# Re-timing of the pipelined graph loop (late input loads, Scalar and Vector side jobs) and reordering of the second layer's first projections

A Trainium2 kernel in raw Bass, reviewed for correctness before it was run.

## The reference

~~~python
import numpy as np
import jax
import jax.numpy as jnp
def _softmax(x, axis=-1):
    return jax.nn.softmax(x, axis=axis)
def _gelu(x):
    return jax.nn.gelu(x, approximate=True)
def _silu(x):
    return jax.nn.silu(x)
def _sigmoid(x):
    return jax.nn.sigmoid(x)
def _layernorm(x, axis=-1, eps=1e-05):
    m = jnp.mean(x, axis=axis, keepdims=True)
    v = jnp.var(x, axis=axis, keepdims=True)
    return (x - m) / jnp.sqrt(v + eps)
def _scatter_add(tgt, idx, src, axis=0):
    return tgt.at[idx].add(src)
def _segment_sum(src, seg, n):
    return jax.ops.segment_sum(src, seg, n)
kernel_name = 'mk_adj_resnorm_d2_adj_r2_c0cbb4'
def setup_inputs(seed: int=0):
    np.random.seed(seed)
    _w = jnp.asarray
    def _rec_inputs():
        import jax
        import jax.numpy as jnp
        _gk = jax.random.key(seed)
        x = -0.006082 + 1.001 * jax.random.normal(jax.random.fold_in(_gk, 1), (64, 128, 64), jnp.float32)
        _a = jax.random.bernoulli(jax.random.fold_in(_gk, 2), 0.125, (64, 128, 128))
        _a = jnp.logical_or(_a, jnp.swapaxes(_a, -1, -2))
        _a = jnp.logical_or(_a, jnp.eye(128, dtype=bool))
        _af = _a.astype(jnp.float32)
        _af = _af * jax.random.uniform(jax.random.fold_in(_gk, 3), (64, 128, 128), jnp.float32, 0.05, 4.42607)
        adj = _af
        return (x, adj)
    x, adj = _rec_inputs()
    def _L0_gnn_setup():
        import jax, jax.numpy as jnp
        import numpy as np
        key = jax.random.key(seed)
        ks = jax.random.split(key, 6)
        B, N, F, H, O = (2, 256, 64, 192, 64)
        x = jax.random.normal(ks[0], (B, N, F), dtype=jnp.float32)
        adj = jax.random.normal(ks[1], (B, N, N), dtype=jnp.float32)
        W1 = jax.random.normal(ks[2], (2 * F, H), dtype=jnp.float32) * (1.0 / np.sqrt(2 * F))
        b1 = jax.random.normal(ks[3], (H,), dtype=jnp.float32) * 0.02
        W2 = jax.random.normal(ks[4], (H, O), dtype=jnp.float32) * (1.0 / np.sqrt(H))
        b2 = jax.random.normal(ks[5], (O,), dtype=jnp.float32) * 0.02
        return {'x': x, 'adj': adj, 'W1': W1, 'b1': b1, 'W2': W2, 'b2': b2}
    _L0_gnn_all = _L0_gnn_setup()
    _L0_gnn_in = {k: v for k, v in _L0_gnn_all.items() if k in ('W1', 'b1', 'W2', 'b2')}
    del _L0_gnn_all
    def _L1_gnn_setup():
        import jax, jax.numpy as jnp
        import numpy as np
        B, L, C, OUT = (32, 512, 64, 64)
        BN_EPS = 1e-05
        key = jax.random.key(seed)
        kH, kA, kW = jax.random.split(key, 3)
        H = jax.random.normal(kH, (B, L, C), dtype=jnp.float32)
        A = jax.random.uniform(kA, (B, L, L), dtype=jnp.float32)
        gamma = jnp.ones((C,), jnp.float32)
        beta = jnp.zeros((C,), jnp.float32)
        W = jax.random.normal(kW, (C, OUT), dtype=jnp.float32) * 0.05
        b = jnp.zeros((OUT,), jnp.float32)
        return {'H': H, 'A': A, 'gamma': gamma, 'beta': beta, 'W': W, 'b': b}
    _L1_gnn_all = _L1_gnn_setup()
    _L1_gnn_in = {k: v for k, v in _L1_gnn_all.items() if k in ('gamma', 'beta', 'W', 'b')}
    del _L1_gnn_all
    return {'x': x, 'adj': adj, 'L0_gnn_W1': _L0_gnn_in['W1'], 'L0_gnn_b1': _L0_gnn_in['b1'], 'L0_gnn_W2': _L0_gnn_in['W2'], 'L0_gnn_b2': _L0_gnn_in['b2'], 'L1_gnn_gamma': _L1_gnn_in['gamma'], 'L1_gnn_beta': _L1_gnn_in['beta'], 'L1_gnn_W': _L1_gnn_in['W'], 'L1_gnn_b': _L1_gnn_in['b']}
def reference(x, adj, L0_gnn_W1, L0_gnn_b1, L0_gnn_W2, L0_gnn_b2, L1_gnn_gamma, L1_gnn_beta, L1_gnn_W, L1_gnn_b):
    import jax
    import jax.numpy as jnp
    def _L0_gnn_ref(x, adj, W1, b1, W2, b2):
        import jax, jax.numpy as jnp
        import numpy as np
        F = x.shape[-1]
        mask = (adj > 0.0).astype(x.dtype)
        W1a, W1b = (W1[:F], W1[F:])
        xj_proj = x @ W1a
        diff = x[:, :, None, :] - x[:, None, :, :]
        h = jax.nn.relu(xj_proj[:, :, None, :] + diff @ W1b + b1)
        hm = jnp.einsum('bjkh,bjk->bjh', h, mask)
        deg = jnp.sum(mask, axis=-1)
        return hm @ W2 + deg[..., None] * b2
    def _L1_gnn_ref(H, A, gamma, beta, W, b):
        import jax, jax.numpy as jnp
        import numpy as np
        B, L, C, OUT = (32, 512, 64, 64)
        BN_EPS = 1e-05
        batch, l, c = H.shape
        Hf = H.reshape(batch * l, c)
        mean = Hf.mean(axis=0)
        var = jnp.mean((Hf - mean) ** 2, axis=0)
        Hn = ((Hf - mean) * jax.lax.rsqrt(var + BN_EPS) * gamma + beta).reshape(batch, l, c)
        d = A.sum(axis=2)
        A_norm = jnp.sqrt(d)[:, :, None] * A * jax.lax.rsqrt(d)[:, None, :]
        A_hat = jnp.eye(l, dtype=A.dtype) - A_norm
        X = Hn @ W + b
        out = jnp.einsum('bij,bjo->bio', A_hat, X)
        return jax.nn.leaky_relu(out, negative_slope=0.01)
    x = _layernorm(x + _L0_gnn_ref(x, adj, L0_gnn_W1, L0_gnn_b1, L0_gnn_W2, L0_gnn_b2), axis=-1)
    x = _layernorm(x + _L1_gnn_ref(x, adj, L1_gnn_gamma, L1_gnn_beta, L1_gnn_W, L1_gnn_b), axis=-1)
    return x
_drawn_inputs = setup_inputs
def setup_inputs(seed=0):
    import zlib
    import numpy as np
    out = dict(_drawn_inputs(seed))
    spreads = {'L1_gnn_gamma': (1.0, 0.2), 'L1_gnn_beta': (0.0, 0.1), 'L1_gnn_b': (0.0, 0.1)}
    factors = {'L0_gnn_b1': 6.339, 'L0_gnn_b2': 8.0}
    for name, (base, spread) in spreads.items():
        noise = np.random.default_rng([zlib.crc32(name.encode()), seed]).standard_normal(out[name].shape)
        drawn = base * np.exp(spread * noise) if base else spread * noise
        out[name] = jnp.asarray(drawn.astype(out[name].dtype))
    for name, factor in factors.items():
        out[name] = (out[name] * factor).astype(out[name].dtype)
    return out
~~~

## The kernel before

This version passed the check below.

Parts that the change does not touch are left out, as marked.

~~~python
import concourse.bass as bass
from concourse import mybir
from contextlib import ExitStack
def gnn_kernel(nc, x, adj, W1, b1, W2, b2, gamma, beta, W, bvec, out):
    f32, bf16 = mybir.dt.float32, mybir.dt.bfloat16
    ALU, ACT, AX = mybir.AluOpType, mybir.ActivationFunctionType, mybir.AxisListType
    NB, N, F = x.shape
    H = W1.shape[1]
    EPS = 1e-5
    HU = 4
    UNITS = H // HU
    SETS = 8
    C1, HQ = 3, 2
    HH = H // 2
    HALF_UNITS = UNITS // 2
    PARTS = 3
    PROWS, QROWS = PARTS, PARTS * HU
    QP0 = PROWS * SETS
    BANKS = 4
    LAG = 4
    RING = 4
    BIG = float(2 ** 60)
    PAIRS = NB // 2
    EU = UNITS // 2
    WLOADS, QSTORES = SETS, C1
    assert UNITS == SETS * C1 * HQ and N == 128 and 2 * F == 128
    ctx = ExitStack()
    with ctx:
        def sb(name, shape, dt=f32):
            return ctx.enter_context(nc.sbuf_tensor(name, shape, dt))
        def sem(name):
            return ctx.enter_context(nc.semaphore(name))
        GB = 8
        GROUPS = NB // GB
# ... lines 35 to 39 left out
        at_less = sb("at_less", [128, N])
        x_all = sb("x_all", [128, NB, F])
        x1t_all = sb("x1t_all", [128, PAIRS, N])
        a_in = [sb(f"a_in{i}", [128, N]) for i in range(2)]
# ... lines 44 to 80 left out
        w2_sb = sb("w2_sb", [HH, 2, F])
        lw = sb("lw", [128, F])
        lb_row = sb("lb_row", [1, F])
        gb = sb("gb", [128, 2])
        havg = sb("havg", [128, 128])
        hdif = sb("hdif", [128, 128])
# ... lines 87 to 102 left out
        d_bank = [ctx.enter_context(nc.psum_tensor(f"d_bank{i}", [128, 512], f32)) for i in range(BANKS)]
        s_bank = [ctx.enter_context(nc.psum_tensor(f"s_bank{i}", [128, 512], f32)) for i in range(2)]
        bx = ctx.enter_context(nc.psum_tensor("bx", [128, 512], f32))
        by = ctx.enter_context(nc.psum_tensor("by", [128, 512], f32))
        x_bank = [d_bank[0], d_bank[1], s_bank[0], s_bank[1]]
        a_bank = [d_bank[2], d_bank[3], bx, by]
        q_dram = [nc.dram_tensor(f"q_scratch{i}", (SETS, HU, PARTS, C1, HQ * N), f32, kind="Internal").ap()
                  for i in range(2)]
        p_dram = [nc.dram_tensor(f"p_scratch{i}", (PARTS, HH, HQ * N), f32, kind="Internal").ap()
                  for i in range(2)]
        w1_in, w2_in, b_in, l1_in, x_all_in = (sem(n) for n in ("w1_in", "w2_in", "b_in", "l1_in", "x_all_in"))
        a_loaded, x_loaded = [sem(f"a_loaded{i}") for i in range(2)], sem("x_loaded")
        pool_step, dve_step, act_setup = sem("pool_step"), sem("dve_step"), sem("act_setup")
# ... lines 116 to 136 left out
        stats_made, bn_ready, bn_comb, wbn_ready, e_psum = sem("stats_made"), sem("bn_ready"), sem("bn_comb"), sem("wbn_ready"), sem("e_psum")
        shift_ready, e_ready = sem("shift_ready"), sem("e_ready")
        rs_ready, less_ready, at_scaled = sem("rs_ready"), sem("less_ready"), sem("at_scaled")
        nsd_made = sem("nsd_made")
# ... lines 141 to 151 left out
            with eng.Fori(1, PAIRS - 1) as pair:
                program(2 * pair, 0, False, False)
                program(2 * pair + 1, 1, False, False)
            program(NB - 2, 0, False, False, True)
            program(NB - 1, 1, False, True, True)
        @block.sync
        def _(sp):
            sp.dma_start(x_in[:, :, :], x[0:2].rearrange("b j f -> j b f")).then_inc(x_loaded, 16)
            w1_v = W1.rearrange("(t f) h -> f t h", t=2)
            sp.dma_start(w_raw[0:F], w1_v).then_inc(w1_in, 16)
            sp.dma_start(w_raw[F:128], w1_v).then_inc(w1_in, 16)
            sp.dma_start(b1_row[:, :], b1.rearrange("(a h) -> a h", a=1)).then_inc(b_in, 16)
            sp.dma_start(a_in[0][:, :], adj[0]).then_inc(a_loaded[0], 16)
            sp.dma_start(b2_row[:, :], b2.rearrange("(a h) -> a h", a=1)).then_inc(b_in, 16)
            sp.dma_start(a_in[1][:, :], adj[1]).then_inc(a_loaded[1], 16)
            sp.dma_start(w2_sb[:, :, :], W2.rearrange("(t h) o -> h t o", t=2)).then_inc(w2_in, 16)
            def value(v):
                if isinstance(v, int):
                    return v
                reg = sp.alloc_register()
                sp.reg_mov(reg, v)
                return sp.snap(reg, donate=True)
            def counts(n):
                return {"parts": value(n + 1), "wq_before": value(16 * WLOADS * (n - 1)),
                        "mv_before": value(16 * (n - 1)), "d_before": value(EU * (n - 1)),
                        "q_stored": value(16 * QSTORES * (n + 1)), "p_stored": value(16 * (n + 1))}
            def operands(cnt, par, first_use):
                sp.wait_ge(tq_split, cnt["parts"])
                if not first_use:
                    sp.wait_ge(wq_loaded, cnt["wq_before"])
                    sp.wait_ge(mv_loaded, cnt["mv_before"])
                for c1 in range(C1):
                    sp.dma_start(q_dram[par][:, :, :, c1].rearrange("s h i k -> (s h) i k"),
                                 tparts[par][c1:HH:C1, :, 1].rearrange("p i q k -> p i (q k)")).then_inc(q_stored, 16)
                sp.wait_ge(tp_split, cnt["parts"])
                sp.dma_start(p_dram[par].rearrange("i t k -> t i k"),
                             tparts[par][:, :, 0].rearrange("p i q k -> p i (q k)")).then_inc(p_stored, 16)
                if first_use:
                    sp.wait_ge(wq_init[par], C1)
                    sp.wait_ge(mv_init[par], 1)
                else:
                    sp.wait_ge(d_for_dve, cnt["d_before"])
                sp.wait_ge(q_stored, cnt["q_stored"])
                for s in range(SETS):
                    sp.dma_start(wq[par][QP0 + s:QP0 + SETS * QROWS:SETS, :, s].rearrange("r c q k -> r c (q k)"),
                                 q_dram[par][s].rearrange("h i c k -> (h i) c k")).then_inc(wq_loaded, 16)
                sp.wait_ge(p_stored, cnt["p_stored"])
                sp.dma_start(mv[par][0:QP0].rearrange("p h c q k -> p (h c q k)"),
                             p_dram[par].rearrange("i (s m) k -> (i s) (m k)", s=SETS)).then_inc(mv_loaded, 16)
            operands(counts(0), 0, True)
            sp.dma_start(x_all[:, :, :], x.rearrange("b j f -> j b f")).then_inc(x_all_in, 16)
            for i in range(2):
                rows = slice(F * i, F * i + F)
                sp.dma_start(lw[rows], W).then_inc(l1_in, 16)
                sp.dma_start(gb[rows, 0:1], gamma.rearrange("(c a) -> c a", a=1)).then_inc(l1_in, 16)
                sp.dma_start(gb[rows, 1:2], beta.rearrange("(c a) -> c a", a=1)).then_inc(l1_in, 16)
            sp.dma_start(lb_row[:, :], bvec.rearrange("(a h) -> a h", a=1)).then_inc(l1_in, 16)
            def graph(b, par, first, last, last_pair=False):
                ahead, done, pairs_done = value(b + 2), value(b + 1), value(b // 2 + 1)
                cnt = counts(b + 1)
                if not last_pair:
                    sp.wait_ge(at_psum, done)
                    sp.wait_ge(d_done, done)
                    sp.dma_start(a_in[par][:, :], adj[bass.ds(ahead, 1)].rearrange("a j k -> (a j) k"))\
                        .then_inc(a_loaded[par], 16)
                if par == 0 and not last_pair:
                    sp.wait_ge(xt_psum, pairs_done)
                    sp.dma_start(x_in[:, :, :], x[bass.ds(ahead, 2)].rearrange("b j f -> j b f"))\
                        .then_inc(x_loaded, 16)
                if not last:
                    operands(cnt, 1 - par, first)
            graphs(sp, graph)
            for g in range(GROUPS):
                sp.wait_ge(yf_ready, g + 1)
                sp.dma_start(out[GB * g:GB * g + GB].rearrange("b j o -> j b o"), x_all[:, GB * g:GB * g + GB])\
                    .then_inc(out_stored, 16)
            sp.wait_ge(out_stored, 16 * GROUPS)
        @block.gpsimd
        def _(pool):
            steps = [0]
            def link(ins):
                steps[0] += 1
                ins.then_inc(pool_step, 1)
                pool.wait_ge(pool_step, steps[0])
            link(nc.gpsimd.memset(ident[:, :], 0.0))
            nc.gpsimd.affine_select(out=ident[:, :], in_=ident[:, :], compare_op=ALU.not_equal, fill=1.0,
                                    base=0, pattern=[[-1, 128]], channel_multiplier=1).then_inc(ident_ready, 1)
            link(nc.gpsimd.memset(pat_w[:, :], 0.0))
            for i in range(PROWS):
                link(nc.gpsimd.affine_select(out=pat_w[:, :], in_=pat_w[:, :], compare_op=ALU.not_equal, fill=1.0,
                                             base=-SETS * i, pattern=[[-1, SETS]], channel_multiplier=1))
            rows = SETS * PARTS
            link(nc.gpsimd.memset(pat_m[:, :], 1.0))
            link(nc.gpsimd.affine_select(out=pat_m[:, :], in_=pat_m[:, :], compare_op=ALU.is_ge, fill=0.0,
                                         base=-QP0, pattern=[[-rows, HU]], channel_multiplier=1))
            nc.gpsimd.affine_select(out=pat_m[:, :], in_=pat_m[:, :], compare_op=ALU.is_ge, fill=0.0,
                                    base=QP0 + rows - 1, pattern=[[rows, HU]], channel_multiplier=-1)\
                .then_inc(pats_ready, 1)
            for i in range(2):
                nc.gpsimd.memset(qn[i][:, PARTS], 1.0).then_inc(qn_ones, 1)
            nc.gpsimd.memset(eps[:, :], EPS).then_inc(pow_consts, 1)
            nc.gpsimd.memset(half_down[:, :], -0.5).then_inc(pow_consts, 1)
            def split_t(n, par):
                for t in (1, 0):
                    pool.wait_ge(t_copied, 2 * n + 2 - t)
                    for i in range(1, PARTS):
                        part = tparts[par][:, i, t].rearrange("p q k -> p (q k)")
                        before = tparts[par][:, i - 1, t].rearrange("p q k -> p (q k)")
                        if i == 2:
                            pool.wait_ge(t_step, 2 * n + (1 if t else 2))
                        nc.gpsimd.tensor_tensor(part, before, hi(before)[:, 1::2], ALU.subtract)\
                            .then_inc(t_step if i == 1 else tq_split if t else tp_split, 1)
            def split_q(n, par):
                pool.wait_ge(pq_copied, n + 1)
                nc.gpsimd.tensor_tensor(pn[par][:, :], pn[par][:, :], b1_all[:, :], ALU.add).then_inc(q_step, 1)
                for i in range(1, PARTS):
                    t = qn[par]
                    if i == 2:
                        pool.wait_ge(q_step, 2 * n + 2)
                    nc.gpsimd.tensor_tensor(t[:, i], t[:, i - 1], hi(t[:, i - 1])[:, 1::2], ALU.subtract)\
                        .then_inc(q_step if i == 1 else q_split, 1)
            def degree_power(n, par):
# ... lines 274 to 303 left out
            split_q(0, 0)
            def graph(b, par, first, last, last_pair=False):
                if not last:
                    split_t(b + 1, 1 - par)
                    degree_power(b + 1, 1 - par)
                if not first:
                    finish_hm(b - 1, 1 - par, isinstance(b, int) and b == 1)
                if not last:
                    subtract_identity(b + 1)
                if not first:
                    rstd(b - 1)
                if not last:
                    split_q(b + 1, 1 - par)
                if par == 0 and not first:
                    keep_x1(b)
            def keep_x1(b):
                pool.wait_ge(x1_ready, b)
                pool_copy = nc.gpsimd.tensor_copy(x_all[:, bass.ds(b - 2, 2)], x1[:, :, :])
                pool_copy.then_inc(x1_kept, 1)
            graphs(pool, graph)
# ... lines 324 to 328 left out
            def add_x(g):
                pool.wait_ge(zl_ready, g + 1)
                if g == 0:
                    pool.wait_ge(x1_kept, PAIRS)
                nc.gpsimd.tensor_tensor(x_all[:, GB * g:GB * g + GB], zz[g], x_all[:, GB * g:GB * g + GB], ALU.add)\
                    .then_inc(y2_ready, 1)
            def scale_shift(g):
# ... lines 336 to 350 left out
        def _(act):
# ... lines 352 to 382 left out
                act.wait_ge(rs_ready, n + 1)
                nc.scalar.activation(at_all[:, bass.ds(n, 1)].rearrange("p a k -> p (a k)"), at_less[:, :],
                                     ACT.Identity, scale=rs_now[par][:, 0:1]).then_inc(at_scaled, 1)
            def copy_pq(n, par, first_use):
                act.wait_ge(pq_psum, n + 1)
                if not first_use:
                    act.wait_ge(contracted, UNITS * (n - 1))
                    act.wait_ge(hm_ready, n - 1)
                nc.scalar.activation(pn[par][:, :], bx[:, 0:H], ACT.Copy)
                nc.scalar.activation(qn[par][:, 0], bx[:, H:2 * H], ACT.Copy).then_inc(pq_copied, 1)
            def copy_sums(b, par, half, first_use):
                act.wait_ge(contracted, UNITS * b + HALF_UNITS * (half + 1))
                if not first_use and half == 0:
                    act.wait_ge(hm_ready, b - 1)
                nc.scalar.activation(sums[par][:, half].rearrange("p i h -> p (i h)"),
                                     s_bank[half][:, 0:(PARTS + 1) * HH], ACT.Copy).then_inc(s_copied, 1)
            def copy_hmt(o, first_use):
                act.wait_ge(hmt_psum, o + 1)
                if not first_use:
                    act.wait_ge(l0_psum, o)
                nc.scalar.activation(hm_t[:, :, :].rearrange("p t k -> p (t k)"), by[0:HH, 0:2 * N], ACT.Copy)\
                    .then_inc(hmt_copied, 1)
            def copy_x1t(pair):
                act.wait_ge(x1t_psum, pair + 1)
                nc.scalar.activation(x1t_all[:, bass.ds(pair, 1)].rearrange("p a k -> p (a k)"), by[:, 0:N], ACT.Copy)\
                    .then_inc(x1t_copied, 1)
            act.wait_ge(pats_ready, 1)
            fill_mv(0)
            copy_xt(0)
            copy_at(0, True)
            fill_wq(0, 1)
            act.wait_ge(bias_t_ready, 1)
            copy_t_q(0, 0, True)
            copy_t_p(0)
            copy_pq(0, 0, True)
            fill_wq(0, 2)
            fill_mv(1)
            fill_wq(1, 2)
            nc.scalar.preload_act_table(ACT.Sigmoid)
            def graph(b, par, first, last, last_pair=False):
                for v in range(EU):
                    act.wait_ge(d_for_act, EU * b + v + 1)
                    if not (first and v < RING):
                        act.wait_ge(contracted, UNITS * b + 2 * (v - RING) + 1)
                    nc.scalar.activation(ind_a[v % RING][:, :], d_bank[2 * v % BANKS][:, :], ACT.Sigmoid, scale=BIG)\
                        .then_inc(act_ind, 1)
                    if v == 0 and not last:
                        copy_t_q(b + 1, 1 - par, first)
                    if v == 1 and not last:
                        copy_t_p(1 - par)
                    if v == 3 and not first:
                        copy_sums(b - 1, 1 - par, 1, True)
                    if v == 5 and not last:
                        copy_at(b + 1, False)
                    if v == 9 and first:
                        scale_at(0, 0)
                    if v == 21 and not last:
                        scale_at(b + 1, 1 - par)
                    if v == 11 and not first:
                        copy_hmt(b - 1, isinstance(b, int) and b == 1)
                    if v == 14:
                        copy_sums(b, par, 0, isinstance(b, int) and b < 2)
                    if v == 17 and not last:
                        copy_pq(b + 1, 1 - par, first)
                    if v == 19 and par == 0 and not last_pair:
                        copy_xt(b // 2 + 1)
                    if v == 23 and par == 0 and not first:
                        copy_x1t(b // 2 - 1)
            graphs(act, graph)
            copy_sums(NB - 1, 1, 1, True)
            copy_hmt(NB - 1, False)
            copy_x1t(PAIRS - 1)
            def copy_xe(g):
                act.wait_ge(xw_psum, g + 1)
                nc.scalar.activation(xe[g].rearrange("p b f -> p (b f)"), x_bank[g % 4][:, :], ACT.Copy)\
                    .then_inc(xe_ready, 1)
            def normalise(g):
                act.wait_ge(g_ready, g + 1)
                for k in range(GB):
                    y = x_all[:, GB * g + k]
                    ins = nc.scalar.activation(y, y, ACT.Identity, bias=g_shift[g % 2][:, k:k + 1],
                                               scale=g_scale[g % 2][:, k:k + 1])
                ins.then_inc(yf_ready, 1)
            AHEAD = 5
            for g in range(AHEAD):
                copy_xe(g)
            for g in range(GROUPS):
                if g + AHEAD < GROUPS:
                    copy_xe(g + AHEAD)
                normalise(g)
        @block.vector
        def _(dve):
            steps = [0]
            def link(ins):
                steps[0] += 1
                ins.then_inc(dve_step, 1)
                dve.wait_ge(dve_step, steps[0])
            nc.vector.memset(ones[:, :], 1.0)
            nc.vector.memset(ones_bf[:, :], 1.0)
            for i in range(2):
                nc.vector.memset(w_nat[i][:, :, :], 0.0)
                nc.vector.memset(w_t[i][:, :, :, :], 0.0)
            link(nc.vector.memset(w_bn[:, :, :], 0.0))
# ... lines 486 to 506 left out
            def weights(i):
                rows = slice(F * i, F * i + F)
                for t in range(2):
                    reorder(w_t[i][rows, t], w_diff[rows, t])
                nc.vector.tensor_copy(w_nat[i][rows, 0], w_sign[rows, 0])
                return nc.vector.tensor_copy(w_nat[i][rows, 1], w_raw[rows, 1])
            def fill_wq(i, c):
                dve.wait_ge(pats_ready, 1)
# ... lines 515 to 528 left out
            def degree(n, par):
                dve.wait_ge(a_loaded[par], 16 * (n // 2 + 1))
                nc.vector.tensor_reduce(d_now[par][:, :], a_in[par][:, :], AX.X, ALU.add).then_inc(d_done, 1)
            def make_masks(n, par):
                dve.wait_ge(at_copied, n + 1)
                at = at_raw[:, :]
                nc.vector.tensor_scalar(mask[par][:, :], at, 0.0, None, ALU.is_gt)
                nc.vector.tensor_scalar(nmask[par][:, :], at, 0.0, None, ALU.is_le).then_inc(masks_made, 1)
            def negative_root(n, par):
                dve.wait_ge(rs_ready, n + 1)
                nc.vector.scalar_tensor_tensor(out=nsd_all[:, bass.ds(n, 1)], in0=d_now[par][:, :], scalar=-1.0,
                                               in1=rs_now[par][:, :], op0=ALU.mult, op1=ALU.mult)\
                    .then_inc(nsd_made, 1)
            def norm_step(o, par, k):
                xo = x_all[:, bass.ds(o, 1)].rearrange("p a f -> p (a f)")
                if k == 0:
                    dve.wait_ge(l0_psum, o + 1)
                    if isinstance(o, int) and o == 0:
                        dve.wait_ge(x_all_in, 16)
                    if par == 0 and not (isinstance(o, int) and o == 0):
                        dve.wait_ge(x1_kept, o // 2)
                        dve.wait_ge(x1t_psum, o // 2)
                    nc.vector.tensor_tensor(x1[:, par], xo, bx[:, 0:F], ALU.add).then_inc(l0_added, 1)
                elif k == 1:
                    dve.wait_ge(l0_added, o + 1)
                    nc.vector.bn_stats(ln_stats[:, :], x1[:, par]).then_inc(ln_step, 1)
                elif k == 2:
                    nc.vector.bn_aggr(ln_mv[:, :], ln_stats[:, :]).then_inc(var_ready, 1)
                elif k == 3:
                    dve.wait_ge(rstd_ready, o + 1)
                    nc.vector.tensor_scalar(x1[:, par], x1[:, par], ln_mv[:, 0:1], ln_rstd[:, 0:1],
                                            ALU.subtract, ALU.mult).then_inc(x1_ready, 1)
            degree(0, 0)
            make_masks(0, 0)
            weights(1).then_inc(weights_ready, 1)
            negative_root(0, 0)
            for c in range(C1 - 1):
                fill_wq(1, c)
            def graph(b, par, first, last, last_pair=False):
                for w in range(EU):
                    if w == 16 and not first:
                        dve.wait_ge(ln_step, b)
                    dve.wait_ge(d_for_dve, EU * b + w + 1)
                    if not (first and w < RING):
                        dve.wait_ge(contracted, UNITS * b + 2 * (w - RING) + 2)
                    nc.vector.scalar_tensor_tensor(
                        out=ind_v[w % RING][:, :].rearrange("p (h k) -> p h k", k=N),
                        in0=d_bank[(2 * w + 1) % BANKS][:, :].rearrange("p (h k) -> p h k", k=N), scalar=0.0,
                        in1=mask[par][:, :].unsqueeze(1).broadcast_to([128, HU, N]),
                        op0=ALU.is_gt, op1=ALU.mult).then_inc(dve_ind, 1)
                    if w == 2 and not last:
                        degree(b + 1, 1 - par)
                    if w in (14, 15, 16, 19) and not first:
                        norm_step(b - 1, 1 - par, min(w - 14, 3))
                    if w == 18 and not last:
                        make_masks(b + 1, 1 - par)
                    if w == 21 and not last:
                        negative_root(b + 1, 1 - par)
                    if last_pair and w % 6 == 5 and (w // 6 < 3 or last):
                        chunk_stats(4 * par + w // 6 - par)
            def chunk_stats(i):
                w = PAIRS * N // 8
                dve.wait_ge(x1t_copied, (i + 1) * PAIRS // 8)
                nc.vector.bn_stats(bn_st[:, i], x1t_all[:, :, :].rearrange("p a k -> p (a k)")[:, w * i:w * i + w])\
                    .then_inc(stats_made, 1)
            graphs(dve, graph)
            link(nc.vector.memset(havg[:, :], 0.0))
            link(nc.vector.memset(hdif[:, :], 0.0))
            for i in range(2):
                for j in range(2):
                    r, c = slice(F * i, F * i + F), slice(F * j, F * j + F)
                    src = ident[r, r]
                    link(nc.vector.tensor_scalar(havg[r, c], src, 0.5, None, ALU.mult))
                    link(nc.vector.tensor_scalar(hdif[r, c], src, -0.5 if i else 0.5, None, ALU.mult))
            for k in range(4):
                if k == 2:
                    dve.wait_ge(ln_step, NB)
                norm_step(NB - 1, 1, k)
            chunk_stats(7)
            dve.wait_ge(stats_made, 8)
            nc.vector.bn_aggr(bn_mv[:, :], bn_st[:, :, :].rearrange("p a b -> p (a b)")).then_inc(bn_ready, 1)
            dve.wait_ge(bn_comb, 1)
            link(nc.vector.tensor_copy(bn[:, 0:3], bx[:, 0:3]))
            link(nc.vector.tensor_tensor(bn[:, 3:4], bn[:, 2:3], bn[:, 2:3], ALU.mult))
            nc.vector.tensor_scalar(bn[:, 3:4], bn[:, 3:4], bn[:, 1:2], EPS, ALU.add, ALU.add).then_inc(bn_var, 1)
            dve.wait_ge(bn_rstd, 1)
            dve.wait_ge(l1_in, 112)
            link(nc.vector.tensor_tensor(bn[:, 5:6], bn[:, 4:5], gb[:, 0:1], ALU.mult))
            for i in range(2):
                r = slice(F * i, F * i + F)
                ins = nc.vector.tensor_scalar(w_bn[r, i], lw[r], bn[r, 5:6], None, ALU.mult)
            ins.then_inc(wbn_ready, 1)
            link(nc.vector.tensor_tensor(bn[:, 6:7], bn[:, 0:1], bn[:, 5:6], ALU.mult))
            link(nc.vector.tensor_tensor(bn[:, 7:8], gb[:, 1:2], bn[:, 6:7], ALU.subtract))
            nc.vector.tensor_copy(shift[:, :], bn[0:F, 7:8].broadcast_to([F, PARTS])).then_inc(shift_ready, 1)
            dve.wait_ge(e_psum, 1)
            link(nc.vector.tensor_copy(e_parts[:, 0], by[0:PARTS, 0:F]))
            for i in range(1, PARTS):
                link(nc.vector.tensor_tensor(e_parts[:, i], e_parts[:, i - 1], hi(e_parts[:, i - 1])[:, 1::2],
                                             ALU.subtract))
            link(nc.vector.tensor_scalar(e_sel[:, :], e_parts[:, 0], ident[0:PARTS, 0:1], None, ALU.mult))
            for i in range(1, PARTS):
                ins = nc.vector.scalar_tensor_tensor(out=e_sel[:, :], in0=e_parts[:, i], scalar=ident[0:PARTS, i:i + 1],
                                                     in1=e_sel[:, :], op0=ALU.mult, op1=ALU.add)
                if i < PARTS - 1:
                    link(ins)
            ins.then_inc(e_ready, 1)
            def grouped(bank):
                return bank[:, :].rearrange("p (b f) -> p b f", f=F)
# ... lines 638 to 648 left out
            def stats(g):
                i = g % 2
                dve.wait_ge(y2_ready, g + 1)
                for k in range(GB):
                    ins = nc.vector.bn_stats(g_st[i][:, k], x_all[:, GB * g + k])
                link(ins)
                if g >= 2:
# ... lines 656 to 668 left out
        def _(pe):
# ... lines 670 to 744 left out
            pe.wait_ge(bias_ready, 1)
            def graph(b, par, first, last, last_pair=False):
                for u in range(UNITS):
                    if u == 0 and not last:
                        pe.wait_ge(pq_copied, b + 1)
                        if par == 1:
                            pe.wait_ge(xt_copied, b // 2 + 2)
                        project_t(b + 1, 1 - par)
                    if u == 6 and not last:
                        if par == 1:
                            pe.wait_ge(xt_copied, b // 2 + 2)
# ... lines 756 to 762 left out
                    if u == 22 and not first:
                        if last:
                            pe.wait_ge(x1t_copied, b // 2)
                        else:
                            pe.wait_ge(at_copied, b + 2)
                        transpose_hm(b - 1)
                    if u == 28 and not first:
                        if last:
                            pe.wait_ge(pq_copied, b + 1)
                        else:
                            pe.wait_ge(t_copied, 2 * b + 4)
                        layer0(b - 1, 1 - par)
                    if u == 34 and not last:
                        if first:
                            pe.wait_ge(t_copied, 2 * b + 4)
# ... lines 778 to 784 left out
                            pe.wait_ge(hmt_copied, b)
                        transpose_xt(b // 2 + 1)
                    if u == 45 and par == 0 and not first:
                        if last_pair:
                            pe.wait_ge(hmt_copied, b)
                        else:
                            pe.wait_ge(xt_copied, b // 2 + 2)
                        transpose_x1(b // 2 - 1)
                    if u == 0:
                        pe.wait_ge(wq_loaded, 16 * WLOADS * (b + 1))
                        pe.wait_ge(mv_loaded, 16 * (b + 1))
                        pe.wait_ge(masks_made, b + 1)
                    if not (first and u < BANKS):
                        pe.wait_ge(dve_ind if u % 2 else act_ind, EU * b + u // 2 - 1)
                    difference(u, par)
                    if u == LAG:
                        pe.wait_ge(q_split, b + 1)
                        if not first:
                            pe.wait_ge(s_copied, 2 * b - 1)
                    if u == LAG + HALF_UNITS and not first:
                        pe.wait_ge(s_copied, 2 * b)
                    if u >= LAG:
                        contract(u - LAG, par)
                    elif not first:
                        contract(UNITS + u - LAG, 1 - par)
            graphs(pe, graph)
            pe.wait_ge(act_ind, EU * NB)
            pe.wait_ge(dve_ind, EU * NB)
            for u in range(UNITS - LAG, UNITS):
                contract(u, 1)
            pe.wait_ge(hmt_copied, NB - 1)
            transpose_hm(NB - 1)
            pe.wait_ge(l0_added, NB - 1)
            layer0(NB - 1, 1)
            transpose_x1(PAIRS - 1)
            pe.wait_ge(bn_ready, 1)
            nc.tensor.matmul(bx[:, 0:2], havg[:, :], bn_mv[:, :], start=True, stop=True)
            nc.tensor.matmul(bx[:, 2:3], hdif[:, :], bn_mv[:, 0:1], start=True, stop=True).then_inc(bn_comb, 1)
            def project_x(g):
                if g >= 4:
                    pe.wait_ge(xe_ready, g - 3)
                for k in range(GB // 2):
                    nc.tensor.matmul(x_bank[g % 4][:, 2 * F * k:2 * F * k + 2 * F],
                                     x1t_all[:, GB // 2 * g + k], w_bn[:, :, :].rearrange("p a f -> p (a f)"),
                                     start=(k == 0), stop=False, skip_group_check=True)
            def add_e(g):
                nc.tensor.matmul(x_bank[g % 4][:, :].rearrange("p (b f) -> p b f", f=F), ones_bf[:, :],
                                 hi(e_sel[:, :])[:, 1::2].unsqueeze(1).broadcast_to([PARTS, GB, F]),
                                 start=False, stop=True, skip_group_check=True).then_inc(xw_psum, 1)
            pe.wait_ge(wbn_ready, 1)
            for g in range(2):
                project_x(g)
            pe.wait_ge(shift_ready, 1)
            nc.tensor.matmul(by[0:PARTS, 0:F], shift[:, :], lw[0:F], start=True, stop=False)
            nc.tensor.matmul(by[0:PARTS, 0:F], ones[:, 0:PARTS], lb_row[:, :], start=False, stop=True)\
                .then_inc(e_psum, 1)
            for g in range(2, 4):
                project_x(g)
            pe.wait_ge(e_ready, 1)
            for g in range(4):
                add_e(g)
            for g in range(GROUPS):
                if g == 0:
                    pe.wait_ge(at_scaled, NB)
                pe.wait_ge(xe_ready, g + 1)
                if g >= 4:
                    pe.wait_ge(zz_ready, g - 3)
                for k in range(GB):
                    ins = nc.tensor.matmul(a_bank[g % 4][:, F * k:F * k + F], at_all[:, GB * g + k],
                                           xe[g][:, k], start=True, stop=True)
                ins.then_inc(ax_psum, 1)
                if g + 4 < GROUPS:
                    project_x(g + 4)
                    add_e(g + 4)
_INS = ["x", "adj", "L0_gnn_W1", "L0_gnn_b1", "L0_gnn_W2", "L0_gnn_b2",
        "L1_gnn_gamma", "L1_gnn_beta", "L1_gnn_W", "L1_gnn_b"]
_OUTS = [((64, 128, 64), "float32")]
def kernel(**inputs):
    import numpy as _np
    import concourse.bacc as _bacc
    from concourse import mybir as _mybir
    from concourse.bass_utils import run_bass_kernel_spmd as _run
    nc = _bacc.Bacc("TRN2", target_bir_lowering=False, num_devices=1)
    arrays, args = {}, []
    for name in _INS:
        a = _np.ascontiguousarray(inputs[name])
        arrays[f"in_{name}_dram"] = a
        args.append(nc.dram_tensor(f"in_{name}_dram", a.shape, _mybir.dt.from_np(a.dtype), kind="ExternalInput").ap())
    for i, (shape, dtype) in enumerate(_OUTS):
        dt = _mybir.dt.from_np(_np.dtype(dtype))
        args.append(nc.dram_tensor(f"out_{i}_dram", shape, dt, kind="ExternalOutput").ap())
    gnn_kernel(nc, *args)
    r = _run(nc, [arrays], core_ids=[0])
    return r.results[0]["out_0_dram"]
~~~

## The change

The change shortens start-up and smooths the steady loop. The bulk load of `x_all` and the second layer's parameters moves behind the operand traffic of the first graph, because neither is needed until later. Small side jobs on the Scalar and Vector engines shift to other unit slots, so that row degrees start earlier and the copies fall where their inputs are ready. In the tail, TensorE issues the shift product after one projection instead of two and adds the shift to each bank as soon as it can, so the copies out of PSUM start earlier.

~~~diff
--- before.py
+++ after.py
@@ -198,15 +198,8 @@
                 sp.wait_ge(p_stored, cnt["p_stored"])
                 sp.dma_start(mv[par][0:QP0].rearrange("p h c q k -> p (h c q k)"),
                              p_dram[par].rearrange("i (s m) k -> (i s) (m k)", s=SETS)).then_inc(mv_loaded, 16)
             operands(counts(0), 0, True)
-            sp.dma_start(x_all[:, :, :], x.rearrange("b j f -> j b f")).then_inc(x_all_in, 16)
-            for i in range(2):
-                rows = slice(F * i, F * i + F)
-                sp.dma_start(lw[rows], W).then_inc(l1_in, 16)
-                sp.dma_start(gb[rows, 0:1], gamma.rearrange("(c a) -> c a", a=1)).then_inc(l1_in, 16)
-                sp.dma_start(gb[rows, 1:2], beta.rearrange("(c a) -> c a", a=1)).then_inc(l1_in, 16)
-            sp.dma_start(lb_row[:, :], bvec.rearrange("(a h) -> a h", a=1)).then_inc(l1_in, 16)
             def graph(b, par, first, last, last_pair=False):
                 ahead, done, pairs_done = value(b + 2), value(b + 1), value(b // 2 + 1)
                 cnt = counts(b + 1)
                 if not last_pair:
@@ -219,8 +212,16 @@
                     sp.dma_start(x_in[:, :, :], x[bass.ds(ahead, 2)].rearrange("b j f -> j b f"))\
                         .then_inc(x_loaded, 16)
                 if not last:
                     operands(cnt, 1 - par, first)
+                if first:
+                    sp.dma_start(x_all[:, :, :], x.rearrange("b j f -> j b f")).then_inc(x_all_in, 16)
+                    for i in range(2):
+                        rows = slice(F * i, F * i + F)
+                        sp.dma_start(lw[rows], W).then_inc(l1_in, 16)
+                        sp.dma_start(gb[rows, 0:1], gamma.rearrange("(c a) -> c a", a=1)).then_inc(l1_in, 16)
+                        sp.dma_start(gb[rows, 1:2], beta.rearrange("(c a) -> c a", a=1)).then_inc(l1_in, 16)
+                    sp.dma_start(lb_row[:, :], bvec.rearrange("(a h) -> a h", a=1)).then_inc(l1_in, 16)
             graphs(sp, graph)
             for g in range(GROUPS):
                 sp.wait_ge(yf_ready, g + 1)
                 sp.dma_start(out[GB * g:GB * g + GB].rearrange("b j o -> j b o"), x_all[:, GB * g:GB * g + GB])\
@@ -429,11 +430,11 @@
                     if v == 0 and not last:
                         copy_t_q(b + 1, 1 - par, first)
                     if v == 1 and not last:
                         copy_t_p(1 - par)
-                    if v == 3 and not first:
+                    if v == 4 and not first:
                         copy_sums(b - 1, 1 - par, 1, True)
-                    if v == 5 and not last:
+                    if v == 6 and not last:
                         copy_at(b + 1, False)
                     if v == 9 and first:
                         scale_at(0, 0)
                     if v == 21 and not last:
@@ -575,15 +576,15 @@
                         out=ind_v[w % RING][:, :].rearrange("p (h k) -> p h k", k=N),
                         in0=d_bank[(2 * w + 1) % BANKS][:, :].rearrange("p (h k) -> p h k", k=N), scalar=0.0,
                         in1=mask[par][:, :].unsqueeze(1).broadcast_to([128, HU, N]),
                         op0=ALU.is_gt, op1=ALU.mult).then_inc(dve_ind, 1)
-                    if w == 2 and not last:
+                    if w == 0 and not last:
                         degree(b + 1, 1 - par)
                     if w in (14, 15, 16, 19) and not first:
                         norm_step(b - 1, 1 - par, min(w - 14, 3))
-                    if w == 18 and not last:
+                    if w == 17 and not last:
                         make_masks(b + 1, 1 - par)
-                    if w == 21 and not last:
+                    if w == 11 and not last:
                         negative_root(b + 1, 1 - par)
                     if last_pair and w % 6 == 5 and (w // 6 < 3 or last):
                         chunk_stats(4 * par + w // 6 - par)
             def chunk_stats(i):
@@ -831,18 +832,19 @@
                 nc.tensor.matmul(x_bank[g % 4][:, :].rearrange("p (b f) -> p b f", f=F), ones_bf[:, :],
                                  hi(e_sel[:, :])[:, 1::2].unsqueeze(1).broadcast_to([PARTS, GB, F]),
                                  start=False, stop=True, skip_group_check=True).then_inc(xw_psum, 1)
             pe.wait_ge(wbn_ready, 1)
-            for g in range(2):
-                project_x(g)
+            project_x(0)
             pe.wait_ge(shift_ready, 1)
             nc.tensor.matmul(by[0:PARTS, 0:F], shift[:, :], lw[0:F], start=True, stop=False)
             nc.tensor.matmul(by[0:PARTS, 0:F], ones[:, 0:PARTS], lb_row[:, :], start=False, stop=True)\
                 .then_inc(e_psum, 1)
+            project_x(1)
+            pe.wait_ge(e_ready, 1)
+            for g in range(2):
+                add_e(g)
             for g in range(2, 4):
                 project_x(g)
-            pe.wait_ge(e_ready, 1)
-            for g in range(4):
                 add_e(g)
             for g in range(GROUPS):
                 if g == 0:
                     pe.wait_ge(at_scaled, NB)
~~~

## The check

The check is the build for the chip, then a run in the instruction-level simulator with its race detector on. The run must end, and the outputs must be finite and agree with the reference within bounds. The ways it can end:

A. it passes
B. a data race: two accesses to the same memory (SBUF, PSUM or DRAM) that nothing orders, a PSUM bank conflict among them
C. a semaphore race: a wait that different increments can meet, or an increment or clear that is not ordered with a wait and can change what the wait sees
D. deadlock or hang: instructions wait on each other for ever, whether the build finds the cycle, the simulator stops, or the run times out
E. NaN or inf turns up in an output or on the way
F. wrong values: finite, but they differ from the reference by more than the check allows
G. a read of memory that was never written or still holds another tile's data, or an access out of bounds
H. the build refuses the kernel: no space, an operand or instruction that the hardware rules do not allow, or a check of the builder such as low-precision accumulation
I. the chip stops the program with an error

## The review, before the run

Constants: `UNITS` = 48, `EU` = 24, `HALF_UNITS` = 24, `LAG` = 4. All arithmetic is unchanged, so the risk is in ordering and cyclic waits.

**Least trusted place: `copy_sums(b - 1, 1 - par, 1, True)` at v == 4.**
- Slot v=3 needed `contracted` >= 48b-1. Slot v=4 needs 48b+1, so unit 0 of graph b must be contracted before the old sums are copied.
- TensorE contracts that unit at u=4, behind `pe.wait_ge(q_split, b + 1)` and `pe.wait_ge(s_copied, 2 * b - 1)`.
- `s_copied` = 2b-1 is half 0 of graph b-1, copied at v=14 of graph b-1. The moved copy supplies 2b, which TensorE itself first waits for at u=28.
- `q_split` = b+1 comes from `split_q(b)` in GpSimd's graph b-1, before `finish_hm(b - 1)`. It does not need the moved copy, so there is no cycle.
- Unit 24 rewrites `s_bank[1]` at u=28, after `pe.wait_ge(s_copied, 2 * b)`.

**`copy_at` at v == 6.** It follows difference unit 12. The visible bank guard is `pe.wait_ge(at_copied, b + 2)` at u=22. `make_masks` waits on the same semaphore at w=17, so a later copy only delays it.

**`degree` at w == 0.**
- It needs `a_loaded[1-par]`, issued in SP's graph b-1 behind `at_psum` and `d_done` >= b. Both are met in graph b-2. Graph 0 uses the initial load of `adj[1]`.
- SP reloads `a_in` only after `d_done` and `at_psum`, so an earlier degree opens no overwrite.
- `d_now[1-par]` was last read for graph b-1, during graph b-2. Vector waited on `rs_ready` there, which covers GpSimd's read.
- `rs_now` reuse: Vector at w=0 has seen `contracted` >= 48b-6, which implies Scalar is deep in graph b-1, past `scale_at(b-1)`.

**`negative_root` at w == 11.**
- It waits for `rs_ready` >= b+2. GpSimd's graph b runs `split_t(b + 1)`, then `degree_power(b + 1)`, before `finish_hm`, `rstd` and `keep_x1`.
- Those two need Scalar's v=0 and v=1 copies and the degree from w=0. GpSimd's previous graph needs Vector only up to w=19 of graph b-1. The wait may stall but cannot close a cycle.
- The read of `d_now` is ordered through `d_done` and `rs_ready`.

**`make_masks` at w == 17.** The target `mask[1 - par]` is last used in graph b, by `layer0(b - 1, 1 - par)` at u=28. TensorE waits on `masks_made` before the next use.

**Moved loads.**
- `if first:` runs once, in graph 0. `x_all_in` gets 16; `l1_in` gets 7 × 16 = 112, matching `dve.wait_ge(l1_in, 112)`.
- The first visible use of `x_all` is `norm_step(0, ...)` at w=14 of graph 1, behind `dve.wait_ge(x_all_in, 16)`. `keep_x1` overwrites rows only after `x1_ready`, which follows that wait.
- `operands(cnt, 1 - par, first)` ahead of the loads depends on graph 0 work only. The parameters are visibly used only in the tail. A left-out set-up wait on either semaphore would hang, but none of the shown uses suggests one.

**Tail.**
- Each of `x_bank[0..3]` keeps its order: `project_x`, then `add_e`. The start flag is on k == 0 only. The Trainium skill's PSUM page says such a start clears bits only over its own bank and the quadrants written, so interleaving different banks is safe.
- `e_psum` still precedes `e_ready`. Vector needs nothing from `project_x(1)` meanwhile, so no cycle forms.
- `xw_psum` still rises in the order 0, 1, 2, 3, and `copy_xe(g)` waits for g+1. Scalar may read `d_bank[0]` while TensorE writes `s_bank[0]`; these are different banks.
- `s_bank[1]` is free: its last copy precedes `finish_hm`, the last transpose and `bn_ready`.
- `by` is reused as `a_bank[3]` only after `e_ready`, after Vector's copy from it.

Shapes, dtypes and accumulation order are untouched.

Chances: A 91%, B 2.5%, C 1%, D 3.5%, E 0.3%, F 0.7%, G 0.5%, H 0.4%, I 0.1%.

Forecast: A

## The result

The version passed the check.

## Which parts matter

Each of these was run through the same check:

- the change without its part at lines 202 to 208 (from `sp.dma_start(x_all[:, :, :], x.rearrange("b j f -> j b f")).then_inc(x`) of the kernel before: failed with a data race ("RaceCondition: Single-core race (core 0) / READ(x_all) without proper synchronization with prior op WRITE(x_all) that updates x_all_in to 32, but this READ only waited on x_all_in >= 16. The prior op is SDMA packets on HWDGE queue of SP (qSPDynamicHW) engines 0,1,2,3,4,5,6,7,8,9,10,11,12,13,14,15 (#44 on engine 0). / Prior Instruction I-111 :  SP DMACopy out=[dt.float32@x_all_set:[[4096, 128], [64, 64], [1, 64]]] in=[dt.float32@in_x_dram_set:[[256, 32], [8192, 64], [1, 256]]] queue=qSPDynamicHW mode=Copy oob_is_err=True cce_op=AluOpType.bypass single_pac")
- the change without its part at lines 223 to 223 (from `graphs(sp, graph)`) of the kernel before: deadlocked ("DeadlockException: Deadlock detected! / simulate(): machine quiescent with 46 timeline(s) still parked — deadlock: /   core 0 I-1764: parked on SemWait { wait: SyncWait { sync_type: semaphore, id: 104, ant_name: Some("x_all_in"), wait_mode: sem_ge_imm, wait_value: Some(16), wait_reg: None }, receive_overhead_ns: 7 }")
- the change without its part at lines 835 to 844 (from `for g in range(2):`) of the kernel before: passed the check

## Why

**The moved loads.** The two halves of this move need each other, and the runs decide it. The load of `x_all` now stands in SP's graph body behind `if first:`, and its only printed waiter is `dve.wait_ge(x_all_in, 16)` in `norm_step`, taken when o is 0. That call is made in graph 1 at w=14, since `norm_step(b - 1, ...)` runs under `not first`.

- With the old loads kept beside the new ones, the check reported a data race. The second write "updates x_all_in to 32, but this READ only waited on x_all_in >= 16". The wait for 16 covers one load and says nothing of another.
- With the old loads gone and no new ones, nothing increments the semaphore. The run deadlocked with a timeline parked on `x_all_in`, wait value 16.

The passing version therefore loads exactly once. The run fits `first` being true only for graph 0: a second load would lift the count to 32 again. `l1_in` receives 7 × 16 = 112, which is what `dve.wait_ge(l1_in, 112)` asks for.

In code order, SP issues these loads in graph 0 after `operands(cnt, 1 - par, first)`. Its printed waits there on `tq_split` and `tp_split` at 2 are fed by `split_t(1)` in GpSimd's graph 0. Vector's printed wait on `x_all_in` comes in graph 1, so no printed wait of SP ahead of these loads is held up by it.

**`copy_sums` at v == 4.**
- Slot v=4 waits for `contracted` >= 48b+1, so unit 0 of graph b must be contracted. Slot v=3's own wait was for 48b-1, and `copy_sums` itself asks for 48b in either slot.
- TensorE contracts unit 0 at u=4, after `pe.wait_ge(s_copied, 2 * b - 1)`. That count is reached by the half-0 copy at v=14 of graph b-1.
- The moved copy brings `s_copied` to 2b, which TensorE, in the printed code, first asks for at u=28. It lies far behind u=4 in TensorE's order, so this wait closes no cycle.
- Had the wait at u=4 asked for 2b, TensorE would stand before the contraction that Scalar's v=4 needs. By these counts that is a deadlock (not run).

**Vector's side jobs.**
- `degree(b + 1, ...)` at w=0 still precedes `negative_root(b + 1, ...)` at w=11 in Vector's own order. GpSimd runs `degree_power(b + 1, ...)` before `finish_hm`, `rstd` and `keep_x1`, so `rs_ready`, if it is raised there (the body is left out), does not wait on the norm steps of Vector's slots 14 to 19 in the same graph.
- Moving `negative_root` ahead of `degree` on Vector would probably stall for ever (not run; the body of `degree_power` is left out).
- `make_masks` at w=17 overwrites the masks of graph b-1. Vector has just passed `contracted` >= 48b+28, which TensorE reaches at u=31 of graph b, behind `layer0(b - 1, 1 - par)`, the last reader of these masks, at u=28.

**Tail.** Without its reordering the kernel also passed, so correctness does not depend on it. In both orders each bank sees `project_x(g)` before `add_e(g)`, with `start=(k == 0)` true only on the first matmul of each `project_x(g)`.

**Not settled.** The slot moves (v=4, v=6, w=0, w=17, w=11) were never undone one at a time. They passed together, with and without the tail change. Why they are safe rests on the counts above and on bodies that are left out.

## On a chip

No run on a chip is shown, so neither its result nor any gain in time is known. The printed semaphore waits order the moved loads before their printed uses whatever the timing, since one DMA adds 16 to `x_all_in`, the seven on `l1_in` are awaited in full at 112, and the skill's DMA page says that only the full 16 means that all data landed.

## The review in hindsight

The forecast was right. The deciding step was the count on the moved loads: "`if first:` runs once, in graph 0. `x_all_in` gets 16; `l1_in` gets 7 × 16 = 112". The two runs with half of the move left out fail exactly where that count breaks, once with 32 and once with 0. The `copy_sums` argument, with 48b+1 against the wait for 2b-1 at u=4, also stands, though no run isolates it.

One step was thin. For `make_masks` the review said that TensorE waits before the next use, but it did not name what holds back Vector's write. That is `dve.wait_ge(contracted, UNITS * b + 2 * (w - RING) + 2)`, which at w=17 gives 48b+28. The `rs_now` remark under `degree` was in place: `degree` itself writes only `d_now`, but an earlier degree can let GpSimd refill `rs_now` earlier, and Scalar's `scale_at` reads that buffer.

## What to carry to other kernels

When a load is moved, check that its increment is issued exactly once: with a second copy, a read behind a wait for 16 raced with the write that lifts the count to 32, and a missing copy left a wait parked for ever. A wait for at least 16 does not cover a later write to the same buffer that uses the same semaphore. The skill's DMA page gives the unit to count in: a DMA is known to have landed only when its full 16 has arrived.
